# A change to a kernel

A Trainium2 kernel in raw Bass. Each change is traced through the code before it is run; then its result is given, and at the end why.

## The inputs

From the reference program:

~~~python
kernel_name = 'mk_xattn_ffn_d1_seqx_r8_f3c8b1'
~~~

The reference program's inputs, by name, type and shape:

~~~text
x: float32 [64, 64, 256]
ctx_2048: float32 [64, 64, 256]
L0_xattn_Wq: float32 [64, 64]
L0_xattn_bq: float32 [64]
L0_xattn_Wk: float32 [64, 64]
L0_xattn_bk: float32 [64]
L0_xattn_Wv: float32 [64, 64]
L0_xattn_bv: float32 [64]
L0_xattn_Wo: float32 [64, 64]
L0_xattn_bo: float32 [64]
L0_ffn_Wr: float32 [16, 256]
L0_ffn_bias: float32 [16]
L0_ffn_Wg: float32 [16, 256, 128]
L0_ffn_Wu: float32 [16, 256, 128]
L0_ffn_Wd: float32 [16, 128, 256]
L0_ffn_sWg: float32 [256, 128]
L0_ffn_sWu: float32 [256, 128]
L0_ffn_sWd: float32 [128, 256]
~~~

## The kernel

This version passes the check below. Parts that the changes do not touch are left out, as marked.

~~~python
# ... lines 1 to 3 stand in the diff
ALU = mybir.AluOpType
ACT = mybir.ActivationFunctionType
AX = mybir.AxisListType
F32 = mybir.dt.float32
BF16 = mybir.dt.bfloat16
I32 = mybir.dt.int32
class Step:
    def __init__(self, r, i=None, turn=4):
        self.r, self.i, self.turn = r, i, turn
    def batch(self, off=0):
        return self.r + off if self.i is None else self.turn * self.i + (self.r + off)
    def pair(self, off=0):
        h = (self.r + off) // 2
        return h if self.i is None else self.turn // 2 * self.i + h
    def mod(self, n, off=0):
        return (self.r + off) % n
    def odd_pair(self, off=0):
        return (self.r + off) // 2 % 2
# ... lines 22 to 24 left out
    def pairs(self, off, per=1, add=0):
        v = per * ((self.r + off) // 2) + add
        return v if self.i is None else (self.turn // 2 * per) * self.i + v
    def turns(self, off, n, per, add=0):
        v = per * ((self.r + off) // n) + add
        return v if self.i is None else (self.turn // n * per) * self.i + v
    def has(self, off, n=64):
        return self.i is not None or 0 <= self.r + off < n
def wait(eng, sem, value, most=None):
    if isinstance(value, int):
        if most is not None:
            value = min(value, most)
        if value <= 0:
            return
    eng.wait_ge(sem, value)
def xattn_moe(nc, x, ctx_in, w6, bias6, rope, ident_in, w_router, b_router, w_gu, w_down,
              shared_gu, shared_down, counts, below, out):
    NB, C, T = 64, 64, 256
    P = 128
    H, D = 8, 8
    ORDER = (0, 2, 4, 6, 1, 3, 5, 7)
    NP = NB // 2
    PARTS = 3
# ... lines 48 to 50 left out
    EPS = 1e-5
    E, I = 16, 128
    TT = NP
    NS = 80
    ROW = T + 4
    BIG = 1024.0
    REGION = 4224
# ... lines 58 to 65 stand in the diff
    scratch = nc.dram_tensor("parts", (NB, SLOTS, C, T), BF16, kind="Internal").ap()
    with ExitStack() as stack:
# ... lines 68 to 71 left out
        def sem(name):
            return stack.enter_context(nc.semaphore(name))
        X = sb("X", [P, NP, T])
# ... lines 75 to 77 left out
        bias = sb("bias", [P, 6])
# ... lines 79 to 103 left out
        O = sb("O", [P, T])
# ... lines 105 to 108 left out
        mv2 = sb("mv2", [P, 2, 2])
        vv = sb("vv", [P, 2, 4])
        newton = sb("newton", [P, 3])
        ring = sb("ring", [P, RING, ROW])
        xT_all = sb("xT_all", [P, TT, 2, P])
        xTs = [xn[:, i].rearrange("p (c n) -> p c n", c=2) for i in range(2)]
        blank = sb("blank", [P, ROW])[:]
# ... lines 116 to 118 left out
        late = parts_sb[:].bitcast(F32)
        sgu = late[:, 0:512].rearrange("p (c i) -> p c i", c=2)
        sd = late[:, 512:768]
        cnt = sb("cnt", [P, E + TT + NS + E * E])
        low = sb("low", [P, 2, P])
        br = sb("br", [P, E])
        LG = sb("LG", [P, TT * E])
        route_sb = sb("route_sb", [P, 8, W])
        GE, PA, PB, OH0, OH1, MM = [route_sb[:, i] for i in range(6)]
        CU = [route_sb[:, 6 + i] for i in range(2)]
        ix = sb("ix", [P, 2, GROUP])[:]
        m1 = sb("m1", [P, 2, TT])[:]
        slot = sb("slot", [P, 2, TT], I32)
        small = sb("small", [P, 12, E])
        base, total, n_f, end, le, per, ones = [small[:, i] for i in range(7)]
        n_i, fill_at = small[:, 7].bitcast(I32), small[:, 8].bitcast(I32)
# ... lines 135 to 137 left out
        owner, first_row = table[:, 0], table[:, 1]
# ... lines 139 to 143 left out
        sg = work[:, 0:2].rearrange("p a b t -> p a (b t)")
        aT = [work[:, 2 + i].rearrange("p b t -> p (b t)") for i in range(2)]
# ... lines 146 to 153 left out
        bank_a = psum("bank_a")
        bank_b = psum("bank_b")
        tile_bank = (bank_a, bank_b)
        up_bank, mid_bank, down_bank = bank_st, (bank_o, bank_s[2]), bank_s[0:2]
        taken = [((n - 11) % 16 % 3, 1)[(n - 11) % 16 == 15] for n in range(2 * H)]
        S_BANK = (taken[:H], taken[H:])
# ... lines 160 to 203 left out
        s_x2 = sem("s_x2")
# ... lines 205 to 212 stand in the diff
        s_wx = sem("s_wx")
        s_wr = sem("s_wr")
        s_blank = sem("s_blank")
# ... lines 216 to 221 stand in the diff
        s_lge = sem("s_lge")
        s_pos = sem("s_pos")
        s_ex = sem("s_ex")
        s_rt = sem("s_rt")
        s_first = sem("s_first")
        s_fill_at = sem("s_fill_at")
# ... lines 228 to 234 left out
        s_sg = sem("s_sg")
        s_ssi = sem("s_ssi")
        s_sa = sem("s_sa")
        s_sd = sem("s_sd")
        s_sx = sem("s_sx")
# ... lines 240 to 243 left out
        s_a = sem("s_a")
        s_h = sem("s_h")
        s_he = sem("s_he")
        s_d = sem("s_d")
        s_ye = sem("s_ye")
        s_comb = sem("s_comb")
        s_hs = sem("s_hs")
        s_second = sem("s_second")
# ... lines 252 to 257 left out
        DRAIN = 64
        LOOP = None
        def steps(eng, step, first=FIRST, loop=LOOP, last=LAST, turn=4):
# ... lines 261 to 269 left out
        def implied(eng, at, sem_, value):
            if at.i is None:
                wait(eng, sem_, value)
        PAD = 64
# ... lines 274 to 280 stand in the diff
        @block.sync
        def _(sp):
            def load_x(g):
                sp.dma_start(X[:, 4 * g:4 * g + 4, :],
# ... lines 285 to 326 left out
            def step(at):
# ... lines 328 to 366 left out
                if at.has(5):
# ... lines 368 to 370 left out
                    dst = scratch.rearrange("(n b) s c t -> n b c s t", b=2)
                    for half in range(2):
                        to = dst[bass.ds(pair, 1), half:half + 1].rearrange("n b c s t -> (n b c) s t")
                        own = parts[C * half:C * half + C, at.odd_pair(5), qk_]
                        sp.dma_start(to[:, PARTS * qk_:PARTS * qk_ + PARTS], own).then_inc(s_ptw[n], 16)
                        if qk_:
# ... lines 377 to 396 stand in the diff
            sp.wait_ge(s_PV, 2 * NB)
# ... lines 398 to 404 stand in the diff
                    g, m = known(at.batch(3)), at.mod(4, 3)
                    for k in range(2):
                        sp.dma_start(pair_in[:, m, k], res[:, bass.ds(g, 1), k]
# ... lines 408 to 418 left out
        def _(pool):
# ... lines 420 to 426 left out
            nc.gpsimd.memset(blank, 0.0).then_inc(s_blank, 1)
            pool.wait_ge(s_blank, 1)
            nc.gpsimd.iota(blank[:, T:T + 1].bitcast(mybir.dt.int32), pattern=[[0, 1]], base=2 * TT * P,
                           channel_multiplier=1).then_inc(s_blank, 1)
            pool.wait_ge(s_blank, 2)
            nc.gpsimd.memset(ring[:, :, T + 1:ROW], 0.0).then_inc(s_id, 1)
            nc.gpsimd.iota(tile_no[:, 0:1].bitcast(I32), pattern=[[0, 1]], base=0,
# ... lines 434 to 474 stand in the diff
                    wait(pool, s_rope, at.value(1, 7))
# ... lines 476 to 483 left out
                if at.has(2):
# ... lines 485 to 490 left out
                    nc.gpsimd.tensor_tensor(Mb[:, c, 1, :], M[:, c, :], Mb[:, c, 0, :],
                                            ALU.subtract).then_inc(s_msp, 1)
                if at.has(6):
                    p, h = at.odd_pair(6), at.mod(2)
                    wait(pool, s_p2, at.value(1, 7))
                    nc.gpsimd.tensor_tensor(parts[:, p, h, 2, :], rest[:, h], parts[:, p, h, 1, :],
# ... lines 497 to 504 stand in the diff
                        pool.compute_val(at.value(1, -3))
                    apart(pool)
                    wait(pool, s_ye, at.value(1, -3))
                    pool.indirect_dma_start(
# ... lines 509 to 511 left out
                        bounds_check=2 * TT * P - 1, oob_is_err=False).then_inc(s_put[at.mod(8, -4)], 16)
            steps(pool, put, 0, (8, 80), NS + 4, 8)
        @block.scalar
# ... lines 515 to 520 stand in the diff
                    for i in range(1, 4):
                        nc.scalar.activation(Qf[i][PAD:P], Qf[0][PAD:P], ACT.Copy).then_inc(s_padc, 1)
                        nc.scalar.activation(Kf[i][PAD:P], Kf[0][PAD:P], ACT.Copy).then_inc(s_padc, 1)
# ... lines 524 to 526 left out
                for k in range(H):
# ... lines 528 to 532 left out
                    if k == 1 and at.r % 2 == 0 and at.has(6):
                        p, pair = at.odd_pair(6), at.pair(6)
                        act.wait_ge(s_rstd1, 1 if at.i is None and pair < 4 else 2)
                        wait(act, s_proj, at.value(1, 3))
                        apart(act)
                        nc.scalar.activation(xn[:, p, :], X[:, bass.ds(pair, 1), :].rearrange("p a t -> p (a t)"),
                                             ACT.Identity, scale=rstd1[:, bass.ds(pair, 1)],
# ... lines 540 to 550 stand in the diff
                        wait(act, s_mr[m], at.turns(1, 2, 16))
                        nc.scalar.activation(Mt[:, m, :], bank_a[:].bitcast(BF16)[0:4 * H, 0:P], ACT.Copy).then_inc(s_tme, 1)
# ... lines 553 to 562 left out
                    if k == 7 and at.r % 2 == 0 and at.has(-2):
                        wait(act, s_BT, at.pairs(-2, add=1))
                        wait(act, s_WO, at.pairs(-2))
                        nc.scalar.activation(OT[:], bank_b[:, 0:T], ACT.Copy).then_inc(s_BTe, 1)
                    if k == 0 and at.r % 2 == 0 and at.has(-6):
                        wait(act, s_xt, at.pairs(-6, add=1))
# ... lines 569 to 578 stand in the diff
            nc.scalar.activation(prob[:, 0, :], prob[:, 1, :], ACT.Exp).then_inc(s_ex, 1)
            def tile(at, n, base):
                if at.has(0, n):
                    implied(act, at, s_g, at.value(1, base - 1))
                    wait(act, s_t, at.value(1, base + 1))
                    nc.scalar.activation(xTs[at.mod(2)][:], tile_bank[at.mod(2)][:, 0:2 * P]
# ... lines 585 to 607 stand in the diff
            def stats(first, end):
                for p in range(first, end + 1):
                    if p < end:
# ... lines 611 to 617 left out
            def scales(first, end):
# ... lines 619 to 621 left out
                nc.vector.scalar_tensor_tensor(shift1[:, first:end], mv1[:, first:end, 0], -1.0,
                                               rstd1[:, first:end], ALU.mult, ALU.mult).then_inc(s_rstd1, 1)
            stats(0, 4)
            dve.wait_ge(s_w, 48)
            nc.vector.tensor_copy(ident_b[:], ident[:]).then_inc(s_bo, 1)
# ... lines 627 to 633 stand in the diff
                dve.wait_ge(s_rt, done[0])
            def by_expert(t):
# ... lines 636 to 642 stand in the diff
                nc.vector.tensor_scalar(base, cnt[:, 0:E], 1024.0, float(REGION), ALU.add, ALU.mult).then_inc(s_const, 1)
                dve.wait_ge(s_const, 3)
# ... lines 645 to 703 stand in the diff
                if n == 3:
                    op = nc.vector.tensor_copy(n_f, n_i)
                if n == 4:
                    nc.vector.tensor_scalar(per, n_f, -float(P), float(REGION), ALU.mult, ALU.add)
                    op = nc.vector.tensor_tensor_scan(end, ones, n_f, 0.0, ALU.mult, ALU.add)
                if n == 5:
                    op = nc.vector.tensor_scalar(le, end, tile_no[:, 1:2], None, ALU.is_le)
                if n == 6:
                    nc.vector.tensor_reduce(tab_f[:, 2:3], le, AX.X, ALU.add)
                    op = nc.vector.tensor_tensor(per, per, le, ALU.mult)
                if n == 7:
                    nc.vector.tensor_scalar(tab_f[:, 0:1], tab_f[:, 2:3], float(E - 1), None, ALU.min)
                    op = nc.vector.tensor_reduce(tab_f[:, 3:4], per, AX.X, ALU.add)
                if n == 8:
                    op = nc.vector.scalar_tensor_tensor(tab_f[:, 1:2], tile_no[:, 1:2], float(P), tab_f[:, 3:4],
                                                        ALU.mult, ALU.add)
# ... lines 720 to 725 stand in the diff
                    if at.r % 2 == 1 and at.has(-3) and k == 3:
                        wait(dve, s_x2, at.pairs(-3, add=1))
                    if at.r % 2 == 1 and at.has(-3) and k == 4:
                        wait(dve, s_st2, at.pairs(-3, add=1))
# ... lines 730 to 737 left out
                    if k == 2 and at.r % 2 == 1 and at.has(-3):
                        pair = at.pair(-3)
# ... lines 740 to 743 left out
                    if k == 3 and at.r % 2 == 1 and at.has(-3):
                        nc.vector.bn_stats(st2[:], X[:, bass.ds(at.pair(-3), 1), :]
# ... lines 746 to 766 stand in the diff
                            constants()
                        wait(dve, s_lg, at.pairs(-6, add=1))
# ... lines 769 to 779 left out
                    if k == 5 and at.has(-1):
# ... lines 781 to 787 left out
                        half = at.mod(2, -1)
                        if half == 0:
                            wait(dve, s_BT, at.pairs(-1, add=-1))
                        nc.vector.tensor_tensor(
                            On[at.odd_pair(-1)][:, :, C * half:C * half + C]
                            .rearrange("p a (j g e) -> p a j g e", g=2, e=D), o[:, :, :, :, 0:D],
                            rden[:].rearrange("p (a j g o) -> p a j g o", a=2, g=2, o=1)
# ... lines 795 to 823 stand in the diff
                        nc.vector.tensor_tensor(by_expert(Lm), by_expert(LG), over_experts(m1[:, 0, :]),
                                                ALU.subtract).then_inc(s_ex, 1)
                if at.i is None and at.r in rest_of_pairs:
# ... lines 827 to 853 left out
            nc.vector.tensor_tensor(gate[:, 0, :], prob[:, 3, :], prob[:, 0, :], ALU.mult)
            then(nc.vector.tensor_tensor(gate[:, 1, :], prob[:, 1, :], prob[:, 0, :], ALU.mult))
# ... lines 856 to 861 stand in the diff
                    for n in range(4):
                        last = nc.vector.scalar_tensor_tensor(
                            (half_sum[4 * (g % 2) + n], X[:, 4 * g + n, :])[k], pair_in[:, g % 4, k, n, :],
# ... lines 865 to 872 stand in the diff
            pe.wait_ge(s_w, 48)
            nc.tensor.matmul(bank_a[:, 0:1], w[:, 5, :], bias[:, 5:6], start=True, stop=True).then_inc(s_bo, 1)
# ... lines 875 to 878 left out
            def readers(at, bank):
                even = at.r % 2 == 0
                if bank is bank_a:
                    return ((s_tme, at.value(1, 1), NB), (s_On, at.value(1, -1), NB),
                            (s_Ve, at.pairs(0 if even else 1, add=1), NP))
                last, norm = (-4, -8) if even else (-3, -7)
# ... lines 885 to 890 stand in the diff
                if group == 0:
                    wait(pe, s_Ve, at.pairs(0, add=1))
                    wait(pe, s_Oe, at.value(1, 0))
                b = at.mod(2, off)
                for chunk in range(2):
                    for j in range(4):
                        first = 32 * (H * (2 * chunk + b) + 2 * j + group) - (D + 1) * group
# ... lines 898 to 902 left out
            def step(at):
                even = at.r % 2 == 0
                for k in range(H):
# ... lines 906 to 944 left out
                    if even and k == 2 and at.has(-6):
# ... lines 946 to 948 left out
                        for c in range(2):
                            last = nc.tensor.matmul(bank_b[:, 0:E], xT_all[:, at.pair(-6), c, :], wr[:, c, :],
                                                    start=(c == 0), stop=(c == 1))
                        last.then_inc(s_lg, 1)
# ... lines 953 to 959 stand in the diff
                                            ident_b[:]).then_inc(s_TM, 1)
# ... lines 961 to 988 left out
                    if not even and k == 7 and at.has(-5):
                        wait(pe, s_xs, at.pairs(-5, add=1))
                        held(at, bank_b, (s_rope, at.value(1, 7), NB))
                        if at.i is None:
                            wait(pe, s_x2, at.pairs(-3, add=1), NP)
                        for c in range(2):
# ... lines 995 to 1011 stand in the diff
                                                    start=True, stop=True)
                        last.then_inc(s_tabt, 1)
                    n = shared_tile(at, k)
                    if n == 0:
# ... lines 1016 to 1035 stand in the diff
            pe.wait_ge(s_owner, 1)
            def tile(at, n, base, load, gate_up, down):
                if at.has(0, n):
# ... lines 1039 to 1041 left out
                    for c in range(2):
                        last = nc.tensor.transpose(tile_bank[at.mod(2)][:, P * c:P * c + P],
                                                   rows_[:, P * c:P * c + P], ident[:])
                    last.then_inc(s_t, 1)
                if at.has(-1, n):
# ... lines 1047 to 1053 stand in the diff
                        last = nc.tensor.matmul(up_bank[m][:, 0:2 * I], xTs[m][:, c, :], weights(c),
                                                start=(c == 0), stop=(c == 1))
                    last.then_inc(s_g, 1)
                if at.has(-2, n):
                    m = at.mod(2, -2)
                    implied(pe, at, s_he, at.value(1, base - 3))
                    wait(pe, s_a, at.value(1, base - 1))
                    nc.tensor.transpose(mid_bank[m][:, 0:P], ar[m][:], ident[:]).then_inc(s_h, 1)
# ... lines 1062 to 1068 stand in the diff
                    weights = down(at)
                    nc.tensor.matmul(down_bank[m][:, 0:T], aT[m][:, 0:P], weights,
                                     start=True, stop=True).then_inc(s_d, 1)
# ... lines 1072 to 1086 left out
            def expert_of(at, off):
                e = nc.values_load(owner[0:1, bass.ds(at.batch(off), 1)], engines=[mybir.EngineType.PE],
                                   min_val=0, max_val=E - 1,
                                   skip_runtime_bounds_check_because="a count of experts, at most E - 1 by its minimum")
# ... lines 1091 to 1096 stand in the diff
    from concourse.bass_utils import run_bass_kernel_spmd as run
    H, D, T = 8, 8, 256
# ... lines 1099 to 1117 left out
    E, P = 16, 128
# ... lines 1119 to 1133 left out
~~~

## The check

Each version is built for the chip and then run in the instruction-level simulator with its race detector on. The run must end, and the outputs must be finite and agree with the reference within bounds. A version can fail by a data race, a semaphore race, a deadlock, NaN or inf, wrong values, a read of memory that it has not written, or a refusal by the build. The simulator fills memory that was never written with NaN and refuses most reads of bytes that still belong to an earlier tile.

## Change 1, to the kernel above

~~~diff
--- before.py
+++ after.py
@@ -1,3 +1,4 @@
+import itertools
 from contextlib import ExitStack
 import concourse.bass as bass
 from concourse import mybir
@@ -58,8 +59,19 @@
     BLANK = E * REGION
     RING = 12
     GROUP = 4
+    SIZES = (4,) * 7 + (2, 2)
+    GROUPS = len(SIZES)
     W = GROUP * E
-    ROUTE = 20
+    def first_of(g):
+        return sum(SIZES[:g])
+    def ranked(g, ops):
+        return 1 + sum(16 + n for n in SIZES[:g]) + ops
+    def placed(g, k):
+        return ranked(g, 12 + SIZES[g] + 2 * k + 2)
+    EARLY = 18
+    SPOTS = ((64, 3), (64, 5), (64, 7), (65, 3), (65, 6), (66, 3), (68, 1), (68, 4), (68, 6), (69, 1), (69, 4),
+             (69, 6), (70, 0), (70, 2), (70, 4), (70, 6), (71, 0), (71, 2), (71, 4), (71, 6), (72, 0))
+    LATE_COPY = 28
     slots = nc.dram_tensor("slots", (BLANK + P, ROW), F32, kind="Internal").ap()
     results = nc.dram_tensor("results", (2 * TT * P, T), F32, kind="Internal").ap()
     SLOTS = PARTS + 2 * PARTS - 1
@@ -205,8 +217,6 @@
         s_st2 = sem("s_st2")
         s_guess = sem("s_guess")
         s_nw = sem("s_nw")
-        s_vv = sem("s_vv")
-        s_sh2 = sem("s_sh2")
         s_mv2 = sem("s_mv2")
         s_bo = sem("s_bo")
         s_beff = sem("s_beff")
@@ -216,6 +226,7 @@
         s_fill = sem("s_fill")
         s_id = sem("s_id")
         s_xs = sem("s_xs")
+        s_xc = sem("s_xc")
         s_xt = sem("s_xt")
         s_xte = sem("s_xte")
         s_lg = sem("s_lg")
@@ -274,7 +285,12 @@
         MINUS = -1.0058441162109375
         Qf, Kf = [q.bitcast(F32) for q in Q], [k.bitcast(F32) for k in K]
         def shared_tile(at, k):
-            return 4 * (at.r - DRAIN) + k // 2 if at.r >= DRAIN and k % 2 == 1 else -1
+            return SPOTS.index((at.r, k)) if (at.r, k) in SPOTS else -1
+        def fill_rows(half, engine):
+            _, rows = nc.values_load_multi_w_load_instructions(
+                fill_at[0:1, E // 2 * half:E // 2 * (half + 1)], engines=[engine], min_val=0, max_val=BLANK - P,
+                skip_runtime_bounds_check_because="a region's first row and a count of at most 4096")
+            return rows
         def apart(eng):
             eng.wait_ge(s_w, 48)
         block = stack.enter_context(nc.Block())
@@ -377,20 +393,20 @@
                             sp.dma_start(to[:, 2 * PARTS:SLOTS], own[:, 0:PARTS - 1, :]).then_inc(s_ptw[n], 16)
             steps(sp, step)
             sp.wait_ge(s_fill_at, 1)
-            for e in range(E):
-                row = nc.values_load(fill_at[0:1, e:e + 1], engines=[mybir.EngineType.SP],
-                                     min_val=0, max_val=BLANK - P,
-                                     skip_runtime_bounds_check_because="a region's first row and a count of at most 4096")
+            for row in fill_rows(0, mybir.EngineType.SP):
                 sp.dma_start(slots[bass.ds(row, P), :], blank).then_inc(s_fill, 16)
             def feed(at):
                 if at.has(0, NS):
                     read = known(at.value(1, -7))
-                    row = nc.values_load(first_row[0:1, bass.ds(at.batch(), 1)], engines=[mybir.EngineType.SP],
+                    row = early[at.r] if at.i is None and at.r < 8 else nc.values_load(first_row[0:1, bass.ds(at.batch(), 1)], engines=[mybir.EngineType.SP],
                                          min_val=0, max_val=BLANK,
                                          skip_runtime_bounds_check_because="at most the blank tile's row by its minimum")
                     alone(s_idc, read)
                     sp.dma_start(xg[:, at.mod(8), :], slots[bass.ds(row, P), :]).then_inc(s_xg[at.mod(8)], 16)
             sp.wait_ge(s_owner, 1)
+            _, early = nc.values_load_multi_w_load_instructions(
+                first_row[0:1, 0:8], engines=[mybir.EngineType.SP], min_val=0, max_val=BLANK,
+                skip_runtime_bounds_check_because="at most the blank tile's row by its minimum")
             sp.wait_ge(s_first, 16 * TT)
             sp.wait_ge(s_second, 16 * TT)
             sp.wait_ge(s_fill, 16 * (E + 1))
@@ -398,7 +414,7 @@
             steps(sp, feed, 0, (8, 72), NS, 8)
             for i in range(8):
                 sp.wait_ge(s_put[i], 16 * (NS // 8))
-            res = results[0:2 * TT * P].rearrange("(k g n p) t -> p g k n t", k=2, n=4, p=P)
+            res = results[0:2 * TT * P].rearrange("(k g p n) t -> p g k n t", k=2, n=4, p=P)
             def gather(at):
                 alone(s_comb, at.value(4, 0))
                 if at.has(3, TT // 4):
@@ -434,41 +450,48 @@
                            channel_multiplier=1).then_inc(s_const, 1)
             def number(g, k):
                 first = GROUP * g % RING
-                wait(pool, (s_second, s_first)[k], 16 * GROUP * (g - 2 if k == 0 else g + 1))
-                nc.gpsimd.iota(ring[:, first:first + GROUP, T:T + 1].bitcast(I32), pattern=[[P, GROUP], [0, 1]],
-                               base=TT * P * k + GROUP * P * g, channel_multiplier=1).then_inc(s_id, 1)
+                if GROUP * g < LATE_COPY:
+                    wait(pool, (s_second, s_first)[k], 16 * GROUP * (g - 2 if k == 0 else g + 1))
+                else:
+                    first = (first + GROUP * k) % RING
+                    wait(pool, s_second, 16 * GROUP * (g - 2 + k))
+                nc.gpsimd.iota(ring[:, first:first + GROUP, T:T + 1].bitcast(I32), pattern=[[1, GROUP], [0, 1]],
+                               base=TT * P * k + GROUP * P * g, channel_multiplier=GROUP).then_inc(s_id, 1)
                 pool.wait_ge(s_id, 2 + 2 * g + k)
-            def scatter(k, first, end):
-                pool.wait_ge(s_rt, 1 + ROUTE * (first // GROUP) + (18, 20)[k])
+            def scatter(g, k, first, end):
+                pool.wait_ge(s_rt, placed(g, k))
+                if k == 1 and first >= LATE_COPY:
+                    pool.wait_ge(s_xc, end - LATE_COPY)
                 for n in range(first, end):
+                    row = (n + GROUP * k if n >= LATE_COPY else n) % RING
                     pool.indirect_dma_start(
                         out=slots, out_offset=bass.IndirectOffsetOnAxis(ap=slot[:, k, n:n + 1], axis=0),
-                        in_=ring[:, n % RING, :], in_offset=None).then_inc((s_first, s_second)[k], 16)
+                        in_=ring[:, row, :], in_offset=None).then_inc((s_first, s_second)[k], 16)
             def step(at):
                 g, half = (at.r - 15) // 8, (at.r - 15) % 8 // 2
-                if at.r % 2 == 1 and 0 <= g < TT // GROUP - 2:
+                if at.r % 2 == 1 and 0 <= g < 6:
                     if half % 2 == 0:
                         number(g, half // 2)
                     n = GROUP * g + 2 * (half % 2)
-                    scatter(half // 2, n, n + 2)
+                    scatter(g, half // 2, n, n + 2)
                 if at.r in (63, 65):
-                    g, k = TT // GROUP - 2, (at.r - 63) // 2
-                    number(g, k)
-                    scatter(k, GROUP * g, GROUP * g + GROUP)
+                    k = (at.r - 63) // 2
+                    number(6, k)
+                    scatter(6, k, 24, 28)
+                if at.r == 65:
+                    number(7, 0)
+                    number(7, 1)
+                if at.r == 67:
+                    for k in range(2):
+                        scatter(7, k, 28, 30)
                 if at.r % 2 == 0 and at.has(-4):
                     p = at.odd_pair(-4)
-                    half, y, t = vv[:, p, 1:2], vv[:, p, 3:4], newton[:, 0:1]
+                    y, t = vv[:, p, 3:4], newton[:, 0:1]
                     wait(pool, s_guess, at.pairs(-4, add=1))
-                    n = 0
-                    for _ in range(3):
-                        for dst, a, b, op in ((t, y, y, ALU.mult), (t, t, half, ALU.mult),
-                                              (t, newton[:, 1:2], t, ALU.subtract), (y, y, t, ALU.mult)):
-                            wait(pool, s_nw, at.pairs(-4, 14, n))
-                            nc.gpsimd.tensor_tensor(dst, a, b, op).then_inc(s_nw, 1)
-                            n += 1
-                    wait(pool, s_nw, at.pairs(-4, 14, n))
+                    nc.gpsimd.tensor_tensor(y, vv[:, p, 0:1], newton[:, 1:2], ALU.pow).then_inc(s_nw, 1)
+                    wait(pool, s_nw, at.pairs(-4, 3, 1))
                     nc.gpsimd.tensor_tensor(t, mv2[:, p, 0:1], y, ALU.mult).then_inc(s_nw, 1)
-                    wait(pool, s_nw, at.pairs(-4, 14, n + 1))
+                    wait(pool, s_nw, at.pairs(-4, 3, 2))
                     nc.gpsimd.tensor_tensor(vv[:, p, 0:1], newton[:, 2:3], t, ALU.subtract).then_inc(s_nw, 1)
                 if at.has(6):
                     p, h = at.odd_pair(6), at.mod(2)
@@ -497,8 +520,7 @@
                                             ALU.subtract).then_inc(s_pt, 1)
             steps(pool, step)
             for k in range(2):
-                number(TT // GROUP - 1, k)
-                scatter(k, TT - GROUP, TT)
+                scatter(8, k, 30, 32)
             def put(at):
                 if at.has(-4, NS):
                     if at.i is not None:
@@ -515,6 +537,11 @@
         def _(act):
             act.wait_ge(s_mv1, 4)
             nc.scalar.activation(std1[:, 0:4], mv1[:, 0:4, 1], ACT.Sqrt, bias=eps[:, 0:1]).then_inc(s_std1, 1)
+            fills = []
+            def shared_silu(n):
+                wait(act, s_sa, n - 1)
+                wait(act, s_sg, n + 1)
+                nc.scalar.activation(sg[:, n % 2, 0:I], up_bank[n % 2][:, 0:I], ACT.Silu).then_inc(s_ssi, 1)
             def step(at):
                 if at.i is None and at.r == -5:
                     act.wait_ge(s_pad, 3)
@@ -540,11 +567,15 @@
                                              bias=shift1[:, bass.ds(pair, 1)]).then_inc(s_xn, 1)
                     if k == 6 and at.r % 2 == 0 and at.has(-4):
                         p = at.odd_pair(-4)
-                        wait(act, s_nw, at.pairs(-4, 14, 14))
+                        wait(act, s_nw, at.pairs(-4, 3, 3))
                         wait(act, s_second, at.pairs(-4, 16, 16 - 16 * RING))
                         apart(act)
                         nc.scalar.activation(ring[:, at.pair(-4) % RING, 0:T], X[:, bass.ds(at.pair(-4), 1), :].rearrange("p a t -> p (a t)"),
                                              ACT.Identity, scale=vv[:, p, 3:4], bias=vv[:, p, 0:1]).then_inc(s_xs, 1)
+                        if at.pair(-4) >= LATE_COPY:
+                            act.wait_ge(s_second, 16 * (22 + at.pair(-4) // 30 * 2))
+                            nc.scalar.activation(ring[:, (at.pair(-4) + GROUP) % RING, 0:T], X[:, at.pair(-4), :],
+                                                 ACT.Identity, scale=vv[:, p, 3:4], bias=vv[:, p, 0:1]).then_inc(s_xc, 1)
                     if k == 2 and at.has(1):
                         m = at.mod(2, 1)
                         wait(act, s_TM, at.value(1, 2))
@@ -569,10 +600,13 @@
                         nc.scalar.activation(xT_all[:, at.pair(-6)], bank_b[:, 0:2 * P].rearrange("p (c n) -> p c n", c=2),
                                              ACT.Copy).then_inc(s_xte, 1)
                     n = shared_tile(at, k)
-                    if 0 <= n < TT:
-                        wait(act, s_sa, n - 1)
-                        wait(act, s_sg, n + 1)
-                        nc.scalar.activation(sg[:, n % 2, 0:I], up_bank[n % 2][:, 0:I], ACT.Silu).then_inc(s_ssi, 1)
+                    if 0 <= n < EARLY:
+                        shared_silu(n)
+                    if (at.r, k) == (69, 7):
+                        act.wait_ge(s_fill_at, 1)
+                        fills.extend(fill_rows(1, mybir.EngineType.Activation))
+                    if at.r >= 70 and k % 2 == 1 and (at.r - 70) * 4 + k // 2 < E // 2:
+                        act.dma_start(slots[bass.ds(fills[(at.r - 70) * 4 + k // 2], P), :], blank).then_inc(s_fill, 16)
             steps(act, step)
             act.wait_ge(s_ex, 1)
             nc.scalar.activation(Le[:], Lm[:], ACT.Exp).then_inc(s_ex, 1)
@@ -585,23 +619,26 @@
                                          .rearrange("p (c n) -> p c n", c=2), ACT.Copy).then_inc(s_te, 1)
                 if at.has(-3, n):
                     if at.i is None and at.r == 3:
-                        act.wait_ge(s_sd, TT)
+                        act.wait_ge(s_sd, EARLY)
                     implied(act, at, s_d, at.value(1, base - 4))
                     wait(act, s_h, at.value(1, base - 2))
                     nc.scalar.activation(aT[at.mod(2, -3)][:, 0:P], mid_bank[at.mod(2, -3)][:, 0:P],
                                          ACT.Copy).then_inc(s_he, 1)
                 if at.has(-1, n):
                     if at.i is None and at.r == 1:
-                        act.wait_ge(s_sa, TT)
+                        act.wait_ge(s_sa, EARLY)
                     implied(act, at, s_a, at.value(1, base - 2))
                     wait(act, s_g, at.value(1, base))
                     nc.scalar.activation(sg[:, at.mod(2, -1), 0:I], up_bank[at.mod(2, -1)][:, 0:I],
                                          ACT.Silu).then_inc(s_si, 1)
             steps(act, lambda at: tile(at, NS, 0), 0, (8, 80), NS + 3, 8)
+            act.wait_ge(s_a, NS)
+            for n in range(EARLY, TT):
+                shared_silu(n)
         @block.vector
         def _(dve):
             nc.vector.memset(eps[:], EPS)
-            nc.vector.memset(newton[:, 1:2], 1.5)
+            nc.vector.memset(newton[:, 1:2], -0.5)
             nc.vector.memset(newton[:, 2:3], 0.0)
             for piece, fill in ((Qf[0][PAD:P], 0.0), (Kf[0][PAD:MROW], 0.0), (Kf[0][MROW:P], MINUS)):
                 nc.vector.memset(piece, fill).then_inc(s_pad, 1)
@@ -627,7 +664,7 @@
             scales(0, 4)
             dve.wait_ge(s_bo, 2)
             nc.vector.tensor_tensor(beff[:], bank_a[:, 0:1], bias[:, 4:5], ALU.add).then_inc(s_beff, 1)
-            done = [1 + ROUTE * (TT // GROUP)]
+            done = [ranked(GROUPS, 0)]
             def then(ins):
                 done[0] += 1
                 ins.then_inc(s_rt, 1)
@@ -636,7 +673,8 @@
                 return t[:].rearrange("p (n e) -> p n e", e=E)
             def over_experts(v, n=TT):
                 return v.rearrange("p (n o) -> p n o", o=1).to_broadcast([P, n, E])
-            number = cnt[:, 0:E].rearrange("p (o e) -> p o e", o=1).to_broadcast([P, GROUP, E])
+            def numbers(size):
+                return cnt[:, 0:E].rearrange("p (o e) -> p o e", o=1).to_broadcast([P, size, E])
             def constants():
                 nc.vector.memset(ones, 1.0)
                 nc.vector.memset(CU[0][:, 0:E], 0.0).then_inc(s_const, 1)
@@ -645,59 +683,77 @@
                 nc.vector.tensor_copy(tile_no[:, 1:2], tile_no[:, 0:1].bitcast(I32))
                 nc.vector.tensor_copy(CU[0][0:1, 0:E], base[0:1]).then_inc(s_rt, 1)
             def route(g, n):
-                first = GROUP * g
-                tiles = slice(first, first + GROUP)
-                cu = CU[g % 2]
-                position = bank_a[:, 0:W]
+                first, size = first_of(g), SIZES[g]
+                tiles, cols = slice(first, first + size), E * size
+                cu, last = CU[g % 2], n - 12 - size
+                position = bank_a[:, 0:cols]
+                ge, pa, pb, oh0, oh1, mm = (t[:, 0:cols] for t in (GE, PA, PB, OH0, OH1, MM))
                 k, m = n // 6, n % 6
-                logits, chosen = (((LG[:, E * first:E * first + W], OH0), (PA, OH1))[k]) if n < 12 else (None, None)
-                wait(dve, s_rt, 1 + ROUTE * g + n)
+                logits, chosen = ((LG[:, E * first:E * first + cols], oh0), (pa, oh1), (None, None), (None, None))[k]
+                wait(dve, s_rt, ranked(g, n))
                 if n == 0:
-                    wait(dve, s_lge, first + GROUP)
+                    wait(dve, s_lge, first + size)
                 if n < 12 and m == 0:
                     op = nc.vector.tensor_reduce(m1[:, k, tiles], by_expert(logits), AX.X, ALU.max)
                 if n < 12 and m == 1:
-                    op = nc.vector.tensor_tensor(by_expert(GE), by_expert(logits), over_experts(m1[:, k, tiles], GROUP),
+                    op = nc.vector.tensor_tensor(by_expert(ge), by_expert(logits), over_experts(m1[:, k, tiles], size),
                                                  ALU.is_ge)
                 if n < 12 and m == 2:
-                    op = nc.vector.tensor_tensor(by_expert(PB), by_expert(GE), number, ALU.mult)
+                    op = nc.vector.tensor_tensor(by_expert(pb), by_expert(ge), numbers(size), ALU.mult)
                 if n < 12 and m == 3:
-                    op = nc.vector.tensor_reduce(ix[:, k, :], by_expert(PB), AX.X, ALU.min)
+                    op = nc.vector.tensor_reduce(ix[:, k, 0:size], by_expert(pb), AX.X, ALU.min)
                 if n < 12 and m == 4:
-                    op = nc.vector.tensor_tensor(by_expert(chosen), number, over_experts(ix[:, k, :], GROUP), ALU.is_equal)
+                    op = nc.vector.tensor_tensor(by_expert(chosen), numbers(size), over_experts(ix[:, k, 0:size], size),
+                                                 ALU.is_equal)
                 if n == 5:
-                    op = nc.vector.scalar_tensor_tensor(PA, OH0, -3e38, logits, ALU.mult, ALU.add)
+                    op = nc.vector.scalar_tensor_tensor(pa, oh0, -3e38, logits, ALU.mult, ALU.add)
                 if n == 11:
-                    op = nc.vector.tensor_tensor(MM, OH0, OH1, ALU.add)
-                if 12 <= n < 16:
+                    op = nc.vector.tensor_tensor(mm, oh0, oh1, ALU.add)
+                if n >= 12 and last < 0:
                     j = n - 12
-                    to = cu[:, E * j + E:E * j + 2 * E] if j < GROUP - 1 else CU[(g + 1) % 2][:, 0:E]
+                    to = cu[:, E * j + E:E * j + 2 * E] if j < size - 1 else CU[(g + 1) % 2][:, 0:E]
                     op = nc.vector.tensor_tensor(to, cu[:, E * j:E * j + E], MM[:, E * j:E * j + E], ALU.add)
-                if n in (16, 18):
+                if last in (0, 2):
                     wait(dve, s_pos, g + 1)
-                    if g == TT // GROUP - 1:
+                    if g == GROUPS - 1:
                         dve.wait_ge(s_carry, 1)
-                    op = nc.vector.tensor_tensor((PB, GE)[n // 18], position, (OH0, OH1)[n // 18], ALU.mult)
-                if n in (17, 19):
-                    op = nc.vector.tensor_reduce(slot[:, n // 19, tiles], by_expert((PB, GE)[n // 19]), AX.X, ALU.max)
+                    op = nc.vector.tensor_tensor((pb, ge)[last // 2], position, (oh0, oh1)[last // 2], ALU.mult)
+                if last in (1, 3):
+                    op = nc.vector.tensor_reduce(slot[:, last // 2, tiles], by_expert((pb, ge)[last // 2]), AX.X, ALU.max)
                 op.then_inc(s_rt, 1)
+            DUE = {(64, 6): (7, range(0, 3)), (64, 7): (7, range(3, 6)), (65, 5): (7, range(6, 10)),
+                   (65, 7): (7, range(10, 14)), (66, 4): (7, range(14, 16)), (66, 5): (7, range(16, 18)),
+                   (68, 3): (8, range(0, 4)), (68, 5): (8, range(4, 8)), (68, 7): (8, range(8, 12)),
+                   (69, 0): (8, range(12, 14)), (69, 3): (8, range(14, 18))}
             def due(at, k):
                 g, phase = (at.r - 12) // 8, (at.r - 12) % 8
-                if not 0 <= g < TT // GROUP:
+                if (at.r, k) in DUE:
+                    return DUE[at.r, k]
+                if not 0 <= g < 7:
                     return g, ()
                 if phase == 0:
                     return g, range(2 * k - 6, 2 * k - 4) if k >= 3 else ()
-                if g == TT // GROUP - 1:
-                    return g, {(1, 0): (10, 11, 12, 13), (1, 1): (14, 15), (1, 4): (16, 17), (1, 5): (18, 19)}.get((phase, k), ())
                 return g, {(1, 0): (10, 11), (1, 1): (12, 13), (1, 2): (14, 15), (1, 7): (16, 17),
                            (2, 0): (18, 19)}.get((phase, k), ())
+            def shared_products(n, first, end):
+                if first <= n - 1 < end:
+                    j = n - 1
+                    wait(dve, s_sd, j - 1)
+                    wait(dve, s_ssi, j + 1)
+                    nc.vector.tensor_tensor(aT[j % 2][:, 0:P], sg[:, j % 2, 0:I], up_bank[j % 2][:, I:2 * I],
+                                            ALU.mult).then_inc(s_sa, 1)
+                if first <= n - 3 < end:
+                    j = n - 3
+                    wait(dve, s_sd, j + 1)
+                    nc.vector.tensor_tensor(X[:, j, :], X[:, j, :], down_bank[j % 2][:, 0:T],
+                                            ALU.add).then_inc(s_sx, 1)
             def tables(n):
                 wait(dve, s_tab, n)
                 if n == 0:
                     dve.wait_ge(s_carry, 1)
-                    op = nc.vector.tensor_tensor(total, bank_a[:, W:W + E], base, ALU.subtract)
+                    op = nc.vector.tensor_tensor(total, bank_a[:, 256 - E:256], base, ALU.subtract)
                 if n == 1:
-                    nc.vector.tensor_copy(fill_at, bank_a[:, W:W + E]).then_inc(s_fill_at, 1)
+                    nc.vector.tensor_copy(fill_at, bank_a[:, 256 - E:256]).then_inc(s_fill_at, 1)
                     op = nc.vector.tensor_scalar(n_i, total, float(P - 1), None, ALU.add)
                 if n == 2:
                     op = nc.vector.tensor_scalar(n_i, n_i, 7, None, ALU.logical_shift_right)
@@ -720,6 +776,7 @@
                 if n == 9:
                     op = nc.vector.tensor_scalar(tab_f[:, 1:2], tab_f[:, 1:2], float(BLANK), None, ALU.min)
                 op.then_inc(s_tab, 1)
+            TABLES = {(69, 5): (0, 1, 2), (69, 7): (3, 4, 5), (70, 1): (6, 7), (70, 3): (8, 9)}
             rest_of_pairs = {-6: (4, 6), -5: (6, 14), -4: (14, 23), -3: (23, NP)}
             def step(at):
                 for k in range(H):
@@ -746,21 +803,10 @@
                                            .rearrange("p a t -> p (a t)")).then_inc(s_st2, 1)
                     if k == 4 and at.r % 2 == 1 and at.has(-3):
                         nc.vector.bn_aggr(mv2[:, at.odd_pair(-3), :], st2[:]).then_inc(s_mv2, 1)
-                    if k < 3 and at.r % 2 == 0 and at.has(-4):
-                        v = vv[:, at.odd_pair(-4)]
-                        if k == 0:
-                            wait(dve, s_mv2, at.pairs(-4, add=1))
-                            nc.vector.tensor_scalar(v[:, 0:1], mv2[:, at.odd_pair(-4), 1:2], EPS, None,
-                                                    ALU.add).then_inc(s_vv, 1)
-                        if k == 1:
-                            wait(dve, s_vv, at.pairs(-4, add=1))
-                            nc.vector.tensor_scalar(v[:, 1:2], v[:, 0:1], 0.5, None, ALU.mult)
-                            nc.vector.tensor_scalar(v[:, 2:3].bitcast(I32), v[:, 0:1].bitcast(I32), 1, None,
-                                                    ALU.logical_shift_right).then_inc(s_sh2, 1)
-                        if k == 2:
-                            wait(dve, s_sh2, at.pairs(-4, add=1))
-                            nc.vector.tensor_scalar(v[:, 3:4].bitcast(I32), v[:, 2:3].bitcast(I32), -1.0,
-                                                    float(0x5F3759DF), ALU.mult, ALU.add).then_inc(s_guess, 1)
+                    if k == 0 and at.r % 2 == 0 and at.has(-4):
+                        wait(dve, s_mv2, at.pairs(-4, add=1))
+                        nc.vector.tensor_scalar(vv[:, at.odd_pair(-4), 0:1], mv2[:, at.odd_pair(-4), 1:2], EPS, None,
+                                                ALU.add).then_inc(s_guess, 1)
                     if k == 2 and at.r % 2 == 0 and at.has(-6):
                         if at.i is None and at.r == 6:
                             dve.wait_ge(s_wr, 64)
@@ -795,29 +841,16 @@
                             .to_broadcast([P, 2, H // 2, 2, D]),
                             ALU.mult).then_inc(s_On, 1)
                     n = shared_tile(at, k)
-                    if 1 <= n < TT + 1:
-                        j = n - 1
-                        wait(dve, s_sd, j - 1)
-                        wait(dve, s_ssi, j + 1)
-                        nc.vector.tensor_tensor(aT[j % 2][:, 0:P], sg[:, j % 2, 0:I], up_bank[j % 2][:, I:2 * I],
-                                                ALU.mult).then_inc(s_sa, 1)
-                    if 3 <= n < TT + 3:
-                        j = n - 3
-                        wait(dve, s_sd, j + 1)
-                        nc.vector.tensor_tensor(X[:, j, :], X[:, j, :], down_bank[j % 2][:, 0:T],
-                                                ALU.add).then_inc(s_sx, 1)
+                    shared_products(n, 0, EARLY)
                     g, ops = due(at, k)
                     for n in ops:
                         route(g, n)
-                    if (at.r, k) == (69, 6):
-                        tables(0)
-                        tables(1)
-                    if at.r == 70 and k < 8:
-                        tables(2 + k)
-                    if (at.r, k) == (71, 2):
+                    for t in TABLES.get((at.r, k), ()):
+                        tables(t)
+                    if (at.r, k) == (70, 6):
                         dve.wait_ge(s_tabt, 1)
                         nc.vector.tensor_copy(table[:], bank_a[0:1, 2 * P:4 * P].rearrange("p (a n) -> p a n", a=2)).then_inc(s_owner, 1)
-                    if (at.r, k) == (71, 4):
+                    if (at.r, k) == (71, 1):
                         dve.wait_ge(s_PV, 2 * NB)
                         dve.wait_ge(s_BT, NP)
                         nc.vector.tensor_tensor(prob[:, 1, :], m1[:, 1, :], m1[:, 0, :], ALU.subtract)
@@ -856,6 +889,7 @@
             def combine(g):
                 dve.wait_ge(s_y[g % 4], 32 * (g // 4 + 1))
                 wait(dve, s_comb, 4 * (g - 1))
+                dve.wait_ge(s_sx, 4 * g + 4)
                 for k in range(2):
                     if k == 1:
                         dve.wait_ge(s_hs, 4 * g + 4)
@@ -865,8 +899,14 @@
                             gate[:, k, 4 * g + n:4 * g + n + 1], (X[:, 4 * g + n, :], half_sum[4 * (g % 2) + n])[k],
                             ALU.mult, ALU.add)
                         last.then_inc((s_hs, s_comb)[k], 1)
+            dve.wait_ge(s_d, NS)
+            late = iter(range(EARLY + 1, TT + 3))
+            for n in itertools.islice(late, 11):
+                shared_products(n, EARLY, TT)
             for g in range(TT // 4):
                 combine(g)
+                for n in itertools.islice(late, 2):
+                    shared_products(n, EARLY, TT)
         @block.tensor
         def _(pe):
             pe.wait_ge(s_wd, 32)
@@ -885,6 +925,21 @@
                 return ((s_rope, at.value(1, 6), NB), (s_BTe, at.pairs(last, add=1), NP),
                         (s_x2, at.pairs(-4 if even else -5, add=1), NP),
                         (s_xte, at.pairs(norm if even else -7, add=1), NP), (s_lge, at.pairs(norm, add=1), NP))
+            def shared_matmuls(n, first, end):
+                if first <= n < end:
+                    wait(pe, s_sa, n - 1)
+                    wait(pe, s_xte, n + 1)
+                    for u in range(2):
+                        for c in range(2):
+                            last = nc.tensor.matmul(up_bank[n % 2][:, I * u:I * u + I], sgu[:, c, I * u:I * u + I],
+                                                    xT_all[:, n, c, :], start=(c == 0), stop=(c == 1))
+                    last.then_inc(s_sg, 1)
+                if first <= n - 2 < end:
+                    j = n - 2
+                    wait(pe, s_sa, j + 1)
+                    wait(pe, s_sx, j - 1)
+                    nc.tensor.matmul(down_bank[j % 2][:, 0:T], aT[j % 2][:, 0:P], sd[:],
+                                     start=True, stop=True).then_inc(s_sd, 1)
             def values(at, group):
                 off = -group
                 wait(pe, s_exp, at.value(8, 8 * off + 4 * group + 4))
@@ -953,7 +1008,7 @@
                     if k == 2 and at.has(1):
                         wait(pe, s_msp, at.value(1, 2))
                         if at.r % 8 == 6 and at.r >= 14:
-                            wait(pe, s_rt, 1 + ROUTE * ((at.r - 14) // 8) + 19)
+                            wait(pe, s_rt, placed((at.r - 14) // 8, 1) - 1)
                         held(at, bank_a, (s_On, at.value(1, -1), NB) if even else (s_Ve, at.pairs(1, add=1), NP))
                         nc.tensor.transpose(bank_a[:].bitcast(BF16)[0:4 * H, 0:P],
                                             Mb[:, at.mod(2, 1)].rearrange("p a h -> p (a h)"),
@@ -995,17 +1050,18 @@
                             last = nc.tensor.transpose(bank_b[:, P * c:P * c + P],
                                                        ring[:, at.pair(-5) % RING, P * c:P * c + P], ident[:])
                         last.then_inc(s_xt, 1)
-                    g = (at.r - 13) // 8
-                    last_group = g == TT // GROUP - 1
-                    if at.r % 8 == 5 and 0 <= g < TT // GROUP and k == (2 if last_group else 6):
-                        wait(pe, s_rt, 1 + ROUTE * g + 16)
+                    g = {(66, 1): 7, (69, 2): 8}.get((at.r, k), (at.r - 13) // 8 if at.r % 8 == 5 and k == 6 else -1)
+                    if (at.r, k) in ((66, 1), (69, 2)) or 0 <= g < 7:
+                        cols = E * SIZES[g]
+                        wait(pe, s_rt, ranked(g, 12 + SIZES[g]))
                         held(at, bank_a, (s_On, at.value(1, 0), NB))
-                        nc.tensor.matmul(bank_a[:, 0:W], low[:, 0, :], MM, start=True, stop=False)
-                        nc.tensor.matmul(bank_a[:, 0:W], low[:, 1, :], CU[g % 2], start=False, stop=True).then_inc(s_pos, 1)
-                        if last_group:
-                            nc.tensor.matmul(bank_a[:, W:W + E], low[:, 1, :], CU[(g + 1) % 2][:, 0:E],
+                        nc.tensor.matmul(bank_a[:, 0:cols], low[:, 0, :], MM[:, 0:cols], start=True, stop=False)
+                        nc.tensor.matmul(bank_a[:, 0:cols], low[:, 1, :], CU[g % 2][:, 0:cols], start=False,
+                                         stop=True).then_inc(s_pos, 1)
+                        if g == GROUPS - 1:
+                            nc.tensor.matmul(bank_a[:, 256 - E:256], low[:, 1, :], CU[(g + 1) % 2][:, 0:E],
                                              start=True, stop=True).then_inc(s_carry, 1)
-                    if (at.r, k) == (71, 0):
+                    if (at.r, k) == (70, 5):
                         pe.wait_ge(s_tab, 10)
                         for c in range(2):
                             last = nc.tensor.matmul(bank_a[0:1, P * (2 + c):P * (3 + c)], tab_f[:, c:c + 1], ident[:],
@@ -1016,20 +1072,7 @@
                         pe.wait_ge(s_late, 32)
                         pe.wait_ge(s_exp, H * NB)
                         pe.wait_ge(s_red, H * NB)
-                    if 0 <= n < TT:
-                        wait(pe, s_sa, n - 1)
-                        wait(pe, s_xte, n + 1)
-                        for u in range(2):
-                            for c in range(2):
-                                last = nc.tensor.matmul(up_bank[n % 2][:, I * u:I * u + I], sgu[:, c, I * u:I * u + I],
-                                                        xT_all[:, n, c, :], start=(c == 0), stop=(c == 1))
-                        last.then_inc(s_sg, 1)
-                    if 2 <= n < TT + 2:
-                        j = n - 2
-                        wait(pe, s_sa, j + 1)
-                        wait(pe, s_sx, j - 1)
-                        nc.tensor.matmul(down_bank[j % 2][:, 0:T], aT[j % 2][:, 0:P], sd[:],
-                                         start=True, stop=True).then_inc(s_sd, 1)
+                    shared_matmuls(n, 0, EARLY)
             pe.wait_ge(s_bo, 2)
             pe.wait_ge(s_zero, 7)
             steps(pe, step)
@@ -1047,7 +1090,7 @@
                     m = at.mod(2, -1)
                     implied(pe, at, s_te, at.value(1, base))
                     if at.i is None and at.r == 1:
-                        pe.wait_ge(s_sa, TT)
+                        pe.wait_ge(s_sa, EARLY)
                         pe.wait_ge(s_gu, 16 * 8)
                     weights = gate_up(at)
                     for c in range(2):
@@ -1062,7 +1105,7 @@
                 if at.has(-4, n):
                     m = at.mod(2, -4)
                     if at.i is None and at.r == 4:
-                        pe.wait_ge(s_sx, TT)
+                        pe.wait_ge(s_sx, EARLY)
                         pe.wait_ge(s_wx, 16 * 4)
                     implied(pe, at, s_ye, at.value(1, base - 5))
                     implied(pe, at, s_he, at.value(1, base - 3))
@@ -1091,6 +1134,11 @@
                 expert[(at.i is None, at.r + off)] = e
                 return e
             steps(pe, lambda at: tile(at, NS, 0, slot_rows, slot_gate_up, slot_down), 0, (8, 80), NS + 4, 8)
+            pe.wait_ge(s_a, NS)
+            for n in range(EARLY, TT + 2):
+                if n == EARLY + 2:
+                    pe.wait_ge(s_ye, NS)
+                shared_matmuls(n, EARLY, TT)
 def kernel(**inputs):
     import numpy as np
     import concourse.bacc as bacc
~~~

### Trace

1. The hunks, in order:
- `import itertools`.
- `SIZES` (seven 4s, two 2s), `ranked`, `placed`, `EARLY = 18`, `SPOTS`, `LATE_COPY = 28`.
- `s_vv` and `s_sh2` go, `s_xc` comes. `shared_tile` reads `SPOTS`; `fill_rows` loads eight values.
- SP: half of the fills, eight early `first_row` registers, `res` as `(k g p n)`.
- Pool: new `iota` numbering, ring rows for tiles 28..31, new scatter times, `ALU.pow` for Newton.
- ACT: second ring copy, `shared_silu`, eight fills, a tail for tiles 18..31.
- DVE: constant -0.5, sized `route`, `DUE`, `TABLES`, shorter `vv` work, tail before and between the `combine` calls.
- PE: `shared_matmuls`, position matmuls at (66,1) and (69,2), carry at columns 240:256, waits on `EARLY`, tail.

2. Do the route counts agree? A group has 12 + size + 4 operations, and `ranked` sums 16 + size. Groups 0..6 give 20 each and groups 7 and 8 give 18, so `ranked(9, 0)` = 1 + 140 + 36 = 177, the start of `done`. `DUE` gives group 7 the ranges 0..3, 3..6, 6..10, 10..14, 14..16, 16..18, and group 8 likewise ends at 18. The four-entry `logits` tuple covers n // 6 up to 3. The counts agree.

3. Are the logits there in time? Pair 29 gets its logits at r = 64, k = 2, and group 7 starts at (64,6) with `wait(dve, s_lge, 30)`. Pair 31 comes at r = 68, k = 2, and group 8 starts at (68,3) with 32. PE at (66,1) waits for `ranked(7, 14)`, finished at (65,7), and DVE reads positions from (66,4). PE at (69,2) waits for operations ended at (69,0), and the reads follow at (69,3). At r = 69, k = 6 the old formula gives g = 7, which `0 <= g < 7` excludes. No cycle appears.

4. `bank_a`: positions of groups 7 and 8 take columns 0:32 and the carry takes 240:256. The carry's `start=True` clears only written-bits of the bank, as the Trainium skill's PSUM page states, and the position pair is complete by then. The DVE read of the last group waits for `s_carry`. Table matmuls at (70,5) wait `s_tab` 10, reached at (70,3); the copy at (70,6) waits `s_tabt`. The transpose at k = 2 needs `at.has(1)`, so r <= 62, and cannot touch positions of group 7. `placed(g, 1) - 1` is the old offset of 19.

5. CU alternation: group 7 writes its carry to `CU[0]`, read by PE for group 6. DVE had passed `s_pos` 7 before. Group 8 writes `CU[1]` after `s_pos` 8, and the carry matmul reads `CU[9 % 2]`. Consistent.

6. Ring rows: pairs 28..31 use rows 4..7 and copies use 8..11. For pair 28 (r = 60) the copy waits `s_second` 16 * 22; row 8 last held tile 20, whose second scatter is issued by Pool at r = 59. Pair 30 waits for 24, for rows 10 and 11. Could the first scatter of tile 20 still read row 8? Pool's `number(5, 1)` waits `s_first` 384 before any second scatter of that group, so it cannot.
`number(7, 0)` writes column T of rows 4..7 after 320 (tiles 16..19), `number(7, 1)` rows 8..11 after 384. `scatter` picks (n + 4) % 12 for k = 1 and waits `s_xc` 2, then 4. `s_id` reaches 16 and 17, as waited.

7. Can a `s_second` wait pass early on later scatters' increments? The Trainium skill's DMA page warns that DMAs sharing a semaphore can fill one another's count. `number(7, 1)` waits for 384 with up to 448 issued. All of these come from the one Pool queue. The warning means chip order is not proved by the count alone; how the simulator treats one queue's increments is not printed. The excess of four scatters is no larger than the former wait for 320 with 448 issued. This remains a residual risk, not a shown race.

8. Numbering: `iota` yields 4096k + 512g + 4p + n; `res` splits as k, g, p, n with n = 4, p = 128. These are the same function. Group 7 of `number` covers tiles 28..31 and serves routing groups 7 and 8.

9. Newton: DVE writes `vv` column 0 as variance + EPS, then `s_guess`. Pool computes y = vv0 ^ -0.5, t = mean * y, vv0 = 0 - t, with waits 3q + 1 and 3q + 2; ACT waits for 3q + 3. `newton[:, 1:2]` is written by DVE before `s_guess`. All operands are SBUF. Whether Pool accepts `pow` the Trainium skill does not say.
May DVE rewrite `vv` for pair 30 while ACT's late copy of pair 28 reads it? DVE waited for the logits of pair 28 at r = 62, and those use `xT_all` from ACT's `s_xte` activation, issued after the copy on a FIFO engine. The logit matmul's own wait lies in left-out lines.

10. Fills: ACT loads at (69,7) after `s_fill_at`, set by DVE at (69,5). Steps 70 and 71, odd k, give indices 0..7. `blank` is ordered before ACT through Pool's `s_blank` wait and later `s_nw`. SP waits the full 16 * 17, so mixed queues do not matter. The early registers are loaded after `s_owner`, and serve only r < 8.

11. Early shared tiles: `SPOTS` has 21 entries. At n = 19 PE issues down 17, and at n = 20 DVE adds 17. The old schedule reached r = 72 too. PE at n needs `s_sa` n - 1, made by DVE at spot n - 1; ACT needs `s_sg` n + 1 from the same PE spot. The expert phase waits 18 on `s_sa`, `s_sd`, `s_sx` before reusing `sg`, `up_bank`, `aT`, `down_bank`.

12. Late tiles: ACT and PE wait `s_a` 80 before `sg` and `up_bank`; DVE waits `s_d` 80 before `aT`; PE waits `s_ye` 80 before down 18. By hand: DVE n = 19 makes product 18, giving `s_sa` 19; n = 20 gives 20; PE n = 20 issues down 18, so `s_sd` 19; DVE n = 21 proceeds with product 20 and addition 18. The 11 first trips are n = 19..29, leaving `s_sx` at 27; combines 0..2 drain n = 30..34. `combine(6)` needs 28 and has 32. No wait precedes its producer on DVE.

13. Do `xT_all`, `sgu` and `sd` still hold their data then? `xT_all` is its own tensor and `late` views `parts_sb`. Any alias with `pair_in` or `half_sum` would stand in left-out lines; none is printed. X rows read by `combine` are guarded by `s_sx` 4g + 4.

14. Weighing: no printed line gives a fault. The riskiest new access is the late reuse of `up_bank`, `aT` and `down_bank`, closed by the waits on `s_a`, `s_d` and `s_ye` at `NS`. Residual doubts are hidden aliases of data now living longer, the shared scatter count, and `pow` on Pool. The forecast is a pass.

Verdict before the run: it passes the check (chance of passing: 75 in 100).

### Result

The version failed with a semaphore race.

~~~text
SemaphoreRace: Pool (I-2634) increments semaphore 204:s_second from 352 to 368 and is not ordered after Activation (I-4766)'s wait for it >= 352, which can be met by Pool (I-2611) (incremented it to 336), Pool (I-2614) (incremented it to 352) and also by Pool (I-2614) (incremented it to 352) and this update: on hardware the wait may pass after either.
~~~

## Trying a fix

Activation's wait for `s_second` >= 352 is the new `act.wait_ge(s_second, 16 * (22 + at.pair(-4) // 30 * 2))`, first met at r = 60 for pair 28. Pool issues the second scatters of tiles 20 and 21 at r = 59 (to 336 and 352) and that of tile 22 at r = 61 (352 to 368). Nothing printed makes Pool at r = 61 follow Activation's wait or the two counted scatters, so parts of the third can stand in for a late one. The repair can order later increments after the counted ones. A wait by Pool on its own scatters does so, also for pair 29, without tying Pool to Activation. The wait for 384 of pairs 30 and 31 has the same shape before tile 24's scatter at r = 65, which gets an explicit wait too.

~~~diff
--- before.py
+++ after.py
@@ -474,8 +474,12 @@
                         number(g, half // 2)
                     n = GROUP * g + 2 * (half % 2)
+                    if at.r == 61:
+                        pool.wait_ge(s_second, 16 * 22)
                     scatter(g, half // 2, n, n + 2)
                 if at.r in (63, 65):
                     k = (at.r - 63) // 2
                     number(6, k)
+                    if k == 1:
+                        pool.wait_ge(s_second, 16 * 24)
                     scatter(6, k, 24, 28)
                 if at.r == 65:
~~~

At each new wait exactly the counted scatters have been issued, 22 and then 24, so it can be met and no later increment can fill it. Tiles 22 and 24 are scattered only afterwards, which makes both Activation waits exact and also covers the wait for 384 in `number(7, 1)`. Pool waits only for its own earlier DMAs, so no cycle arises. The remaining risk is a second fault that the first hid, in the late tiles or in aliases on left-out lines. Chance of passing: 77 in 100.

The patched version passed the check.

The run confirms that Pool's waits close the reported race and that the check finds no second fault behind it; the patched version was not run on a chip. It is a cure: tile 22's second scatter now starts only after those of tiles 20 and 21 have landed, and that overlap is given up. The wait for 384 may be spare, since `number(6, 1)` already waits for `s_first` 448 from later scatters; no run tested either new wait alone.

## Why change 1 failed

The Trainium skill's DMA page gives the rule: a DMA's engines post +1 separately, so two DMAs in flight on one semaphore can fill each other's count. Before the change Activation asked at most 272 at r = 60, likely settled already through the wait for `s_first` 384 in `number(5, 1)`. The result on a chip could be wrong (not run): a lagging engine of tile 20 may still be reading ring row 8 when the copy overwrites it.

The trace in hindsight. Step 6 went wrong. It stated the facts ("the copy waits `s_second` 16 * 22", tile 20 "issued by Pool at r = 59"), but then asked only whether a first scatter still read row 8. It assumed that reaching the count meant both second scatters had finished, and did not follow `scatter(g, half // 2, n, n + 2)` for one more trip.

Step 7 cited the correct warning but applied it only to Pool's `number(7, 1)`, and softened it with "All of these come from the one Pool queue"; one queue still runs on 16 engines. Its comparison with the former excess measured size where the question was order. In the patched version Pool has met 384 before it issues the scatters that made that excess. Step 14's "no printed line gives a fault" fell with step 6.

To carry over. When a change makes one engine wait for an intermediate count of a semaphore that another engine's DMAs keep raising, look for the next DMA that engine may issue before the wait passes. The count proves completion only if every later increment is ordered after the wait or after the increments that it counts.
